# A change to a kernel

A Trainium2 kernel in raw Bass. Each change is traced through the code before it is run; then its result is given, and at the end why.

## The inputs

From the reference program:

~~~python
kernel_name = 'mk_prb_d1_jaxref_r8_32df17'
~~~

The reference program's inputs, by name, type and shape:

~~~text
L0_attn_x: float32 [8, 1024, 128]
L0_attn_W_off: float32 [128, 64]
L0_attn_b_off: float32 [64]
L0_attn_W_attn: float32 [128, 32]
L0_attn_b_attn: float32 [32]
L0_attn_W_out: float32 [128, 128]
L0_attn_b_out: float32 [128]
L0_ffn_router_w: float32 [8, 128]
L0_ffn_expert_bias: float32 [8]
L0_ffn_w1: float32 [8, 256, 128]
L0_ffn_w3: float32 [8, 256, 128]
L0_ffn_w2: float32 [8, 128, 256]
L0_ffn_sw1: float32 [2, 256, 128]
L0_ffn_sw3: float32 [2, 256, 128]
L0_ffn_sw2: float32 [2, 128, 256]
~~~

## The kernel

This version passes the check below. Parts that the changes do not touch are left out, as marked.

~~~python
from contextlib import ExitStack
import numpy as np
import concourse.bass as bass
from concourse import mybir
ALU = mybir.AluOpType
ACT = mybir.ActivationFunctionType
AX = mybir.AxisListType
F32 = mybir.dt.float32
F16 = mybir.dt.float16
I32 = mybir.dt.int32
I16 = mybir.dt.int16
U32 = mybir.dt.uint32
P = 128
BATCH, SEQ = 8, 1024
TOK = BATCH * SEQ
NT = TOK // P
BLK = 512
TPB = BLK // P
NB = TOK // BLK
HEADS, POINTS = 8, 4
HP = HEADS * POINTS
E, NSH, HID = 8, 2, 256
NE = E + NSH
NPAIR = E * (E - 1) // 2
PROJ = 2 * HP + E
NQ = 4
RING = 4
ROUTED = -(-((TOK + NPAIR * (P - 1)) // P) // RING) * RING
SLOTS = ROUTED * P
ROWW = 132
CWA, CWB, TOKW = 128, 129, 130
XS = 4096.0
WS = 64.0
EPS = 1e-5
LO16, HI16 = 16, 8
GRP = 8
# ... lines 37 to 42 stand in the diff
    ah = np.arange(HI16 * GRP)
    a_of, g_of = ah // GRP, ah % GRP
    ea, eb = np.array([(a, b) for a in range(E) for b in range(a + 1, E)]).T
# ... lines 46 to 66 left out
def past(t, k):
    return not isinstance(t, int) or t >= k
def pipeline(eng, total, unroll, peel, parts, begin=lambda g: None):
    last = max(lag for lag, _ in parts)
    for s in range(unroll * peel):
        if s % unroll == 0:
            begin(s // unroll)
        for lag, part in parts:
            if s >= lag:
                part((s - lag) // unroll, (s - lag) % unroll)
    if peel < total // unroll:
        with eng.Fori(peel, total // unroll) as g:
            begin(g)
            for r in range(unroll):
                for lag, part in parts:
                    part(g + (r - lag) // unroll, (r - lag) % unroll)
    for s in range(total, total + last):
        if s % unroll == 0:
            begin(s // unroll)
# ... lines 86 to 91 stand in the diff
            return ctx.enter_context(nc.sbuf_tensor(name, shape, dt))
        def sem(name):
            return ctx.enter_context(nc.semaphore(name))
        pAB = ctx.enter_context(nc.psum_tensor("pAB", [P, 4, 512], F32))
        pA, pB = pAB[:, 0:2, :], pAB[:, 2:4, :]
        pY = ctx.enter_context(nc.psum_tensor("pY", [P, 2, 512], F32))
        pV = ctx.enter_context(nc.psum_tensor("pV", [P, 2, 512], F32))
        base = sb("base", [P, NT, P], F32)
        rows = sb("rows", [P, NT, ROWW], I32)
# ... lines 101 to 104 left out
        proj = sb("proj", [P, NT, PROJ], F32)
# ... lines 106 to 109 left out
        csum = sb("csum", [P, P], F32)
        bo_raw = sb("bo_raw", [1, P], F32)
        bo = sb("bo", [P, 2, P], F16)
        units = sb("units", [P, 4, 512], F32)
        silu, hf = units[:, 0:2, :], units[:, 2:4, :]
        xs = units[:].rearrange("p r (j c) -> p r j c", j=TPB)
        h_hi = sb("h_hi", [P, 4, 512], F16)
        h_lo = sb("h_lo", [P, 4, 512], F16)
        c = {}
        hotT = sb("hotT", [P, 2, 8 * P], F16)
# ... lines 120 to 122 left out
        stats = sb("stats", [P, NT, 6], F32)
        st = sb("st", [P, 8, NT], F32)
        rt = sb("rt", [P, 12, NT], F32)
# ... lines 126 to 132 stand in the diff
        pair16 = sb("pair16", [P, NT], F16)
        seg = sb("seg", [P, 8, NPAIR], F32)
        seg16 = sb("seg16", [P, NPAIR], F16)
        segi = sb("segi", [P, 2, NPAIR], I32)
        slot = sb("slot", [P, NT], I32)
        tab16 = sb("tab16", [P, 2], F16)
# ... lines 139 to 155 stand in the diff
        xrT = xT[:, 0].rearrange("p s (r c) -> p (s r) c", c=2 * P)
        yt = sb("yt", [P, RING, P], F32)
        vscr = yt[:].rearrange("p (t r) c -> p t (r c)", t=2)
        tsel = yt[:].rearrange("p r c -> p (r c)").bitcast(F16).rearrange("p (g c) -> p g c", g=BATCH * 2)
# ... lines 160 to 165 left out
        pY16, pV16 = pY[:].bitcast(F16), pV[:].bitcast(F16)
# ... lines 167 to 171 left out
        pad_out = sem("pad_out")
        w_split_hi = sem("w_split_hi")
        w_split = sem("w_split")
# ... lines 175 to 190 left out
        scratch_free = sem("scratch_free")
        gap_ready = sem("gap_ready")
        gap_exp = sem("gap_exp")
        cw_ready = sem("cw_ready")
        seg_ready = sem("seg_ready")
        seg_done = sem("seg_done")
        slot_ready = sem("slot_ready")
        tab_ready = sem("tab_ready")
        tab_done = sem("tab_done")
        experts_ready = sem("experts_ready")
        logit_ready = sem("logit_ready")
        logit_exp = sem("logit_exp")
        tsel_ready = sem("tsel_ready")
        table_done = sem("table_done")
        table_ready = sem("table_ready")
        csum_done = sem("csum_done")
        sorted_in = sem("sorted_in")
        l1 = sem("l1")
        silu_done = sem("silu_done")
        hf_done = sem("hf_done")
        hi_done = sem("hi_done")
        lo_done = sem("lo_done")
        l2 = sem("l2")
        y_read = sem("y_read")
        hot_ready = sem("hot_ready")
        aw_ready = sem("aw_ready")
        hot_turned = sem("hot_turned")
# ... lines 218 to 223 stand in the diff
        d_meta = sem("d_meta")
        d_xt = sem("d_xt")
        d_l1 = sem("d_l1")
# ... lines 227 to 242 left out
        base_blk = base[:].rearrange("p (i j) c -> p i (j c)", j=TPB)
# ... lines 244 to 247 left out
        def _(sp):
            for q in range(NQ):
                sp.dma_start(base_blk[:, NB // NQ * q:NB // NQ * (q + 1), :],
                             x_blk[NB // NQ * q:NB // NQ * (q + 1)].rearrange("i p w -> p i w")).then_inc(x_in[q], 16)
            sp.wait_ge(const_in, 16 * n_const)
            sp.dma_start(sorted_rows.rearrange("(t p) w -> p t w", p=P),
                         c["pad_row"][:].unsqueeze(1).broadcast_to([P, ROUTED, ROWW])).then_inc(pad_out, 16)
            with sp.Fori(1, NE // 2) as g:
                for r in range(2):
# ... lines 257 to 262 stand in the diff
            with sp.Fori(1, ROUTED // RING) as g:
                for r in range(RING):
                    sp.wait_ge(d_turn, RING * g + (r + 1 - RING))
                    sp.wait_ge(d_meta, RING * g + (r + 1 - RING))
                    sp.dma_start(xr[:, r, :], sorted_tiles[bass.ds(RING * g + r, 1)].rearrange("o p w -> p (o w)")
                                 ).then_inc(d_in[r], 16)
            for r in range(RING):
                sp.wait_ge(d_out[r], 16 * (ROUTED // RING))
            for r in range(4):
                sp.dma_start(y_all[:, TPB * r:TPB * r + TPB, :], y_blk[r]).then_inc(y_in[r], 16)
# ... lines 273 to 278 left out
        def _(pe):
            pe.wait_ge(const_in, 16 * n_const)
            pe.matmul(pY[:, 1, 0:P], c["ones32"][:], wo[:], start=True, stop=True).then_inc(csum_done, 1)
            def turn(g, r):
# ... lines 283 to 291 left out
                mm.then_inc(turned, 1)
            def project(g, r):
# ... lines 294 to 297 left out
                for j in range(TPB):
                    for m, (s, w) in enumerate(((0, 0), (0, 1), (1, 0), (1, 1))):
                        mm = pe.matmul(pV[:, r % 2, j * PROJ:(j + 1) * PROJ],
                                       xT[:, bass.ds(i, 1), s, j * P:(j + 1) * P].rearrange("p o c -> p (o c)"),
                                       wp[:, w, :], start=(m == 0), stop=(m == 3))
# ... lines 303 to 321 stand in the diff
                    pe.wait_ge(hf_done, n - 1)
                xi = lambda s: xT[:, bass.ds(2 * b + u // 4, 1), s, :].rearrange("p o c -> p (o c)")
                for bank, col in ((pA, W1), (pB, W3)):
# ... lines 325 to 327 left out
                    mm = pe.matmul(bank[:, u % 2, :], wlo[:, x, w], xi(0), start=False, stop=True)
                mm.then_inc(l1, 1)
            def second_products(b, u):
                n, i, x, h = 8 * b + u, 2 * b + u // 4, (u // 2) % 2, u % 2
                w = slice(W2 + h * P, W2 + (h + 1) * P)
                if u % 4 == 0 and past(i, 2):
                    pe.wait_ge(y_read, i - 1)
                pe.wait_ge(lo_done, n + 1)
                for j in range(TPB):
                    o, t = pY[:, u // 4, j * P:(j + 1) * P], slice(j * P, (j + 1) * P)
                    if u % 4 == 0:
                        pe.matmul(o, c["ones"][:], bo[:, 0, :], start=(j == 0), stop=False, skip_group_check=True)
                        pe.matmul(o, c["ones"][:], bo[:, 1, :], start=False, stop=False, skip_group_check=True)
                    for m, (hid, wt) in enumerate(((h_hi, whi), (h_hi, wlo), (h_lo, whi))):
# ... lines 342 to 375 stand in the diff
                _, values = nc.values_load_multi_w_load_instructions(
                    experts[0:1, bass.ds(RING * g + RING - n, n), :].rearrange("p t k -> p (t k)"),
                    engines=(mybir.EngineType.PE,), min_val=NSH, max_val=NE - 1,
                    skip_runtime_bounds_check_because="the table's entries are NSH plus sums of steps between experts")
                pairs[:] = [None] * (2 * RING - n) + [values[2 * i:2 * i + 2] for i in range(n)]
            def r_turn(g, r):
                t = RING * g + r
                pe.wait_ge(d_in[r], 16 * (g + 1))
                for s in range(2):
                    mm = pe.transpose(pT16[:, s * P:(s + 1) * P], xr16[:, r, s * P:(s + 1) * P], c["ident"][:])
                mm.then_inc(d_turn, 1)
# ... lines 387 to 422 left out
        def _(act):
# ... lines 424 to 431 left out
            def split_high(g, r):
                act.wait_ge(w_in[r], 16 * (g + 1))
                nc.scalar.activation(whi[:, bass.ds(2 * g + r, 1), :].rearrange("p o c -> p (o c)"),
                                     wraw[:, r, :], ACT.Copy, scale=WS).then_inc(w_split_hi, 1)
            nc.scalar.activation(bo[0:1, 0, :], bo_raw[:], ACT.Copy, scale=WS).then_inc(wp_hi, 1)
            act.wait_ge(var_ready, 1)
            nc.scalar.activation(st[:, 5, :], st[:, 4, :], ACT.Sqrt).then_inc(root_ready, 1)
            def rows_high(g, r):
                i = 4 * g + r
                act.wait_ge(xs_ready, i + 1)
                nc.scalar.copy(rows16[:, bass.ds(TPB * i, TPB), 0:P], xs[:, r, :, :]).then_inc(rows_hi, 1)
            def turned_copy(g, r):
                i = 4 * g + r
                act.wait_ge(turned, i + 1)
# ... lines 446 to 462 stand in the diff
                if past(n, 2):
                    act.wait_ge(hf_done, n - 1)
                nc.scalar.activation(silu[:, u % 2, :], pA[:, u % 2, :], ACT.Silu,
                                     scale=1 / (XS * WS)).then_inc(silu_done, 1)
            def hi_unit(b, u):
                n = 8 * b + u
                act.wait_ge(hf_done, n + 1)
# ... lines 470 to 483 stand in the diff
                t = RING * g + r
                act.wait_ge(d_turn, t + 1)
                nc.scalar.copy(xrT[:, r, :], pT16).then_inc(d_xt, 1)
            def r_silu(g, r):
                t = RING * g + r
                act.wait_ge(d_l1, t + 1)
                nc.scalar.activation(silu[:, r % 2, :].rearrange("p (k c) -> p k c", k=2),
                                     pAB[:, 2 * (r % 2):2 * (r % 2) + 2, 0:HID], ACT.Silu,
                                     scale=1 / (XS * WS)).then_inc(d_silu, 1)
# ... lines 493 to 507 left out
        def _(pool):
            nc.gpsimd.memset(bo[:], 0.0).then_inc(bo_zero, 1)
            nc.gpsimd.memset(rows[:, :, 2 * P // 2:ROWW], 0).then_inc(meta_init, 1)
            pool.wait_ge(const_in, 16 * n_const)
            pool.wait_ge(meta_init, 1)
            nc.gpsimd.tensor_copy(rows[:, :, TOKW:TOKW + 1], c["token"][:].unsqueeze(2)).then_inc(meta_init, 1)
            def rows_low(g, r):
                i = 4 * g + r
                pool.wait_ge(rows_hi, i + 1)
                pool.sem_inc(pool_go, 1)
# ... lines 518 to 529 stand in the diff
            def r_lo(g, r):
                t = RING * g + r
                pool.wait_ge(d_hi, t + 1)
                pool.sem_inc(pool_go, 1)
                nc.gpsimd.tensor_tensor(h_lo[:, r % 2, :], hf[:, r % 2, :], h_hi[:, r % 2, :],
                                        ALU.subtract).then_inc(d_lo, 1)
            def r_scatter(g, r):
                pool.wait_ge(d_y, RING * g + r + 1)
                pool.sem_inc(pool_go, 1)
                pool.indirect_dma_start(y_rows, bass.IndirectOffsetOnAxis(ap=yidx[:, r:r + 1].bitcast(U32), axis=0),
                                        yt[:, r, :], None, bounds_check=TOK - 1, oob_is_err=False).then_inc(d_out[r], 16)
            pipeline(pool, ROUTED, RING, 2, [(2, r_lo), (4, r_scatter)])
        @block.vector
        def _(dve):
            v = nc.vector
            steps = [0]
            def then(ins):
                steps[0] += 1
                ins.then_inc(dv, 1)
                dve.wait_ge(dv, steps[0])
            def split_low(g, r):
                row = lambda a: a[:, bass.ds(2 * g + r, 1), :].rearrange("p o c -> p (o c)")
                dve.wait_ge(w_split_hi, 2 * g + r + 1)
                v.scalar_tensor_tensor(row(wlo), wraw[:, r, :], WS, row(whi), ALU.mult, ALU.subtract).then_inc(w_split, 1)
# ... lines 554 to 579 left out
            def normalise(g, r):
# ... lines 581 to 583 left out
                for j in range(TPB):
                    t = TPB * i + j
                    ins = v.tensor_scalar(xs[:, r, j, :], base[:, bass.ds(t, 1), :].rearrange("p o c -> p (o c)"),
                                          st[:, 0, bass.ds(t, 1)], st[:, 7, bass.ds(t, 1)], ALU.subtract, ALU.mult)
                ins.then_inc(xs_ready, 1)
            def read_projections(g, r):
                i = 4 * g + r
                dve.wait_ge(proj_done, i + 1)
                v.scalar_tensor_tensor(proj[:, bass.ds(TPB * i, TPB), :],
# ... lines 593 to 601 stand in the diff
            from_last = c["from_last"][:].unsqueeze(1).broadcast_to([P, NT, E])
            def largest(values, eq, score, out_max, out_rank):
                then(v.tensor_reduce(out_max, values, AX.X, ALU.max))
                then(v.tensor_tensor(eq, values, wide8(out_max), ALU.is_equal))
# ... lines 606 to 615 stand in the diff
            then(v.tensor_scalar(rt[:, 9, :], rt[:, 6, :], 0.5, 2.5, ALU.mult, ALU.add))
# ... lines 617 to 630 stand in the diff
            then(v.tensor_scalar(rt[:, 7, :], rt[:, 7, :], 1 / (XS * WS), None, ALU.mult))
            then(v.tensor_tensor(rt[:, 8, :], rt[:, 7, :], rt[:, 5, :], ALU.mult))
            then(v.tensor_tensor(rt[:, 9, :], rt[:, 7, :], rt[:, 8, :], ALU.subtract))
            then(v.tensor_tensor(rt[:, 10, :], rt[:, 1, :], rt[:, 3, :], ALU.is_gt))
            then(v.tensor_tensor(rt[:, 9, :], rt[:, 9, :], rt[:, 10, :], ALU.mult))
# ... lines 636 to 753 stand in the diff
                if past(RING * g + r, RING):
                    dve.wait_ge(d_y, RING * g + r - RING + 1)
                v.tensor_copy(meta[:, r, :], xr[:, r, CWA:CWA + 4]).then_inc(d_meta, 1)
            def r_hf(g, r):
# ... lines 758 to 760 left out
                for k in range(2):
                    ins = v.scalar_tensor_tensor(hf[:, r % 2, k * HID:(k + 1) * HID],
                                                 pAB[:, 2 * (r % 2) + k, HID:2 * HID], meta32[:, r, k:k + 1],
                                                 silu[:, r % 2, k * HID:(k + 1) * HID], ALU.mult, ALU.mult)
                ins.then_inc(d_hf, 1)
            def r_hT_lo(g, r):
                t = RING * g + r
                dve.wait_ge(d_hturn, t + 1)
                v.tensor_copy(h_lo[:, 2 + r % 2, :], pY16[:, 1, 0:512]).then_inc(d_hT_lo, 1)
            def r_y(g, r):
                t = RING * g + r
                dve.wait_ge(d_l2, t + 1)
                if past(t, RING):
# ... lines 774 to 781 stand in the diff
                    dve.wait_ge(y_in[r], 16 * (q + 1))
                    tiles = base[:, bass.ds(4 * (4 * q + r), TPB), :]
                    v.scalar_tensor_tensor(tiles, y_all[:, bass.ds(4 * (4 * q + r), TPB), :], 1 / WS, tiles,
                                           ALU.mult, ALU.add).then_inc(fin, 1)
# ... lines 786 to 807 left out
    sorted_rows = nc.dram_tensor("sorted_rows", [SLOTS, ROWW], I32, kind="Internal").ap()
# ... lines 809 to 814 left out
~~~

## The check

Each version is built for the chip and then run in the instruction-level simulator with its race detector on. The run must end, and the outputs must be finite and agree with the reference within bounds. A version can fail by a data race, a semaphore race, a deadlock, NaN or inf, wrong values, a read of memory that it has not written, or a refusal by the build. The simulator fills memory that was never written with NaN and refuses most reads of bytes that still belong to an earlier tile.

## Change 1, to the kernel above

~~~diff
--- before.py
+++ after.py
@@ -37,6 +37,11 @@
 NG = HP // GRP
 W1, W3, W2 = 0, HID, 2 * HID
 WCOL = 3 * HID
+UNITS = TOK // BLK * NSH * 2
+ROUND = 8
+ATT = 4
+APAIRS = NT // 2
+GAP_UNIT, SEG_UNIT, TAB_UNIT, TABLE_UNIT, LOGIT_UNIT, SCATTER_UNIT = 3, 7, 12, 14, 14, 12
 def constants():
     p = np.arange(P)
     b_of, h_of = p // GRP, p % GRP
@@ -86,6 +91,16 @@
         for lag, part in parts:
             if s - lag < total:
                 part((s - lag) // unroll, (s - lag) % unroll)
+def straight(lo, hi, parts):
+    for s in range(lo, hi):
+        for lag, part, first, last in parts:
+            if first <= s - lag < last:
+                part((s - lag) // ROUND, (s - lag) % ROUND)
+def rounds(eng, lo, hi, parts):
+    with eng.Fori(lo, hi) as g:
+        for u in range(ROUND):
+            for lag, part, _, _ in parts:
+                part(g + (u - lag) // ROUND, (u - lag) % ROUND)
 def layer_kernel(nc, x, wall, wproj, bproj, w_out, b_out, const, out, sorted_rows, y_rows):
     with ExitStack() as ctx:
         def sb(name, shape, dt):
@@ -126,7 +141,7 @@
         free_hi = whi[:, NSH:, :].rearrange("p e c -> p (e c)").bitcast(F32)
         free_lo = wlo[:, NSH:, :].rearrange("p e c -> p (e c)").bitcast(F32)
         r8 = free_hi[:, 0:4 * NT * E].rearrange("p (k t e) -> p k t e", k=4, t=NT)
-        scratch_a = units[:].rearrange("p u c -> p (u c)")
+        scratch_a = free_lo[:, 0:NT * HP]
         scratch_b = free_hi[:, 0:NT * HP]
         member_row = free_lo[:, NT * HP:].bitcast(F16)[:, 0:NPAIR * NT]
         member = member_row.rearrange("p (q t) -> p q t", q=NPAIR)
@@ -139,17 +154,19 @@
         tab_scr = sb("tab_scr", [P, 2, NPAIR], F32)
         tab_f = sb("tab_f", [P, 2], F32)
         experts = sb("experts", [1, P, 2], I32)
-        weight = sb("weight", [P, NT * HP], F32)
-        wmax = free_hi[:, NT * HP:].rearrange("p (k g) -> p k g", k=2)
-        fl16 = [a[:].rearrange("p u c -> p (u c)") for a in (h_hi, h_lo)]
+        hot = sb("hot", [P, 2, TPB, NG, LO16, GRP], F16)
+        aw = sb("aw", [P, 2, TPB, NG, HI16, GRP], F32)
+        hot_row, aw_row = (a[:].rearrange("p s t g b h -> p (s t g b h)") for a in (hot, aw))
+        wmax = aw_row[:, 0:2 * NT * HEADS].rearrange("p (k t h) -> p k t h", k=2, h=HEADS)
+        fl16 = [free_hi[:, NT * HP:].bitcast(F16), hot_row[:, 0:NT * HP]]
         idx = free_lo[:, NT * HP:].bitcast(I16)
-        ilo = sb("ilo", [P, NT * HP], I16)
-        ihi = sb("ihi", [P, NT * HP], I16)
+        offsets = proj[:, :, 0:HP]
+        weight = proj[:, :, HP:2 * HP]
+        proj_i16 = proj[:].bitcast(I16)
+        ilo, ihi = proj_i16[:, :, 0:HP], proj_i16[:, :, HP:2 * HP]
         table = sb("table", [P, BATCH, 2, HI16 * GRP], F16)
-        proj_row = proj[:].rearrange("p t c -> p (t c)")
-        hot = proj_row[:, 0:2048].bitcast(F16).rearrange("p (g b h) -> p g b h", b=LO16, h=GRP)
-        aw = proj_row[:, 2048:4096].rearrange("p (g a h) -> p g a h", a=HI16, h=GRP)
-        attn = sb("attn", [P, 8], F32)
+        attn = sb("attn", [P, 2, 8], F32)
+        attn_all = sb("attn_all", [P, NT], F32)
         xr = (wraw[:].rearrange("p r c -> p (r c)")[:, 0:RING * ROWW].bitcast(I32)
               .rearrange("p (r w) -> p r w", r=RING))
         meta = sb("meta", [P, RING, 4], I32)
@@ -218,6 +235,7 @@
         hotT_ready = sem("hotT_ready")
         v_done = sem("v_done")
         v_read = sem("v_read")
+        attn_saved = sem("attn_saved")
         attn_added = sem("attn_added")
         d_in = [sem(f"d_in{r}") for r in range(RING)]
         d_turn = sem("d_turn")
@@ -257,6 +275,7 @@
                     sp.wait_ge(w_split, 2 * g + r - 1)
                     sp.dma_start(wraw[:, r, :], wall[bass.ds(2 * g + r, 1)].rearrange("o p w -> p (o w)")
                                  ).then_inc(w_in[r], 16)
+            sp.wait_ge(w_split, NE)
             sp.wait_ge(sorted_in, 16 * NT)
             for r in range(RING):
                 sp.dma_start(xr[:, r, :], sorted_tiles[r]).then_inc(d_in[r], 16)
@@ -303,19 +322,24 @@
                 mm.then_inc(proj_done, 1)
             pe.wait_ge(small_split, 1)
             pipeline(pe, NB, 4, 4, [(0, turn), (1, project)])
-            pe.wait_ge(seg_ready, 1)
-            pe.matmul(pY[:, 0, 0:NPAIR], c["before"][:], seg16[:], start=True, stop=True)
-            pe.matmul(pY[:, 0, 32:32 + NPAIR], c["ones"][:], seg16[:], start=True, stop=True).then_inc(seg_done, 1)
-            pe.wait_ge(tab_ready, 1)
-            for k in range(2):
-                mm = pe.matmul(pY[0:1, 0, (k + 1) * P:(k + 2) * P], tab16[:, k:k + 1], c["ident"][:],
-                               start=True, stop=True)
-            mm.then_inc(tab_done, 1)
-            pe.wait_ge(tsel_ready, 1)
-            for k in range(2):
-                mm = pe.matmul(pV[:, k, :], c["low_sel"][:],
-                               tsel[:, 8 * k:8 * k + 8, :].rearrange("p b c -> p (b c)"), start=True, stop=True)
-            mm.then_inc(table_done, 1)
+            def routing_products(g, u):
+                n = ROUND * g + u
+                if n == SEG_UNIT:
+                    pe.wait_ge(seg_ready, 1)
+                    pe.matmul(pV[:, 0, 0:NPAIR], c["before"][:], seg16[:], start=True, stop=True)
+                    pe.matmul(pV[:, 0, 32:32 + NPAIR], c["ones"][:], seg16[:], start=True, stop=True).then_inc(seg_done, 1)
+                if n == TAB_UNIT:
+                    pe.wait_ge(tab_ready, 1)
+                    for k in range(2):
+                        mm = pe.matmul(pV[0:1, 0, (k + 1) * P:(k + 2) * P], tab16[:, k:k + 1], c["ident"][:],
+                                       start=True, stop=True)
+                    mm.then_inc(tab_done, 1)
+                if n == TABLE_UNIT:
+                    pe.wait_ge(tsel_ready, 1)
+                    for k in range(2):
+                        mm = pe.matmul(pV[:, k, :], c["low_sel"][:],
+                                       tsel[:, 8 * k:8 * k + 8, :].rearrange("p b c -> p (b c)"), start=True, stop=True)
+                    mm.then_inc(table_done, 1)
             def first_products(b, u):
                 n, x, h = 8 * b + u, (u // 2) % 2, u % 2
                 if past(n, 2):
@@ -342,34 +366,41 @@
                         mm = pe.matmul(o, hid[:, u % 4, t], wt[:, x, w], start=False,
                                        stop=(u % 4 == 3 and m == 2), skip_group_check=True)
                 mm.then_inc(l2, 1)
-            def attention(b, u):
-                r = u // 2
+            def turn_hot(g, u):
+                m = ROUND * (g - ATT) + u
                 if u % 2 == 0:
-                    if r == 0:
-                        pe.wait_ge(hot_ready, b + 1)
-                    if past(8 * b + u, 1):
-                        pe.wait_ge(hotT_ready, 4 * b + r)
-                    for k in range(8):
-                        mm = pe.transpose(pV16[:, 0, k * P:(k + 1) * P],
-                                          hot[:, 8 * r + k, :, :].rearrange("p b h -> p (b h)"), c["ident"][:])
-                    mm.then_inc(hot_turned, 1)
-                else:
-                    pe.wait_ge(hotT_ready, 4 * b + r + 1)
-                    if past(8 * b + u, 2):
-                        pe.wait_ge(v_read, 4 * b + r)
-                    for k in range(8):
-                        for s in range(2):
-                            mm = pe.matmul(pV[:, 1, k * 64:(k + 1) * 64], hotT[:, r % 2, k * P:(k + 1) * P],
-                                           table[:, bass.ds(b, 1), s, :].rearrange("p o c -> p (o c)"),
-                                           start=(s == 0), stop=(s == 1))
-                    mm.then_inc(v_done, 1)
-            pe.wait_ge(w_split, NE)
+                    pe.wait_ge(hot_ready, (ROUND // 2) * (g - ATT) + (u // 2 + 1))
+                if past(m, 1):
+                    pe.wait_ge(hotT_ready, m)
+                for k in range(2 * NG):
+                    mm = pe.transpose(pV16[:, 0, k * P:(k + 1) * P],
+                                      hot[:, (u // 2) % 2, 2 * (u % 2) + k // NG, k % NG].rearrange("p b h -> p (b h)"),
+                                      c["ident"][:])
+                mm.then_inc(hot_turned, 1)
+            def pick(g, u):
+                m = ROUND * (g - ATT) + u
+                pe.wait_ge(hotT_ready, m + 1)
+                if past(m, 1):
+                    pe.wait_ge(v_read, m)
+                for k in range(2 * NG):
+                    for s in range(2):
+                        mm = pe.matmul(pV[:, 1, k * 64:(k + 1) * 64], hotT[:, u % 2, k * P:(k + 1) * P],
+                                       table[:, bass.ds(2 * (g - ATT) + u // 4, 1), s, :].rearrange("p o c -> p (o c)"),
+                                       start=(s == 0), stop=(s == 1))
+                mm.then_inc(v_done, 1)
+            pe.wait_ge(w_split, NSH)
             pe.wait_ge(small_split, 2)
-            pe.wait_ge(experts_ready, 1)
+            shared = [(0, first_products, 0, UNITS), (3, second_products, 0, UNITS)]
+            routing = shared[:1] + [(0, routing_products, 0, UNITS)] + shared[1:]
+            both = shared[:1] + [(0, turn_hot, ROUND * ATT, UNITS), (1, pick, ROUND * ATT, UNITS)] + shared[1:]
+            straight(0, 2 * ROUND, routing)
+            rounds(pe, 2, ATT, shared)
             pe.wait_ge(table_ready, 1)
-            pipeline(pe, 4 * NB, 8, 1, [(0, first_products), (0, attention), (2, second_products)])
+            straight(ROUND * ATT, ROUND * (ATT + 1), both)
+            rounds(pe, ATT + 1, UNITS // ROUND, both)
+            straight(UNITS, UNITS + 3, both)
             pe.wait_ge(y_read, NB)
-            pe.wait_ge(v_read, 4 * BATCH)
+            pe.wait_ge(v_read, APAIRS)
             pairs = []
             def load_pairs(g):
                 n = 2 * RING if past(g, 1) else RING
@@ -446,17 +477,18 @@
                 for s, bank in enumerate((pA, pB)):
                     a = nc.scalar.copy(xT[:, bass.ds(i, 1), s, :].rearrange("p o c -> p (o c)"), bank[:, r % 2, :])
                 a.then_inc(xt_ready, 1)
-            pipeline(act, NB, 4, 4, [(0, rows_high), (2, turned_copy)])
-            for r in range(NSH):
-                split_high(0, r)
-            act.wait_ge(gap_ready, 1)
-            nc.scalar.activation(rt[:, 5, :], rt[:, 4, :], ACT.Exp).then_inc(gap_exp, 1)
-            act.wait_ge(logit_ready, 1)
-            nc.scalar.activation(weight[:], weight[:], ACT.Exp).then_inc(logit_exp, 1)
-            act.wait_ge(scratch_free, 1)
-            with act.Fori(1, NE // 2) as g:
-                for r in range(2):
-                    split_high(g, r)
+            def shared_high(g, r):
+                if g == 1 and r < NSH:
+                    split_high(0, r)
+            pipeline(act, NB, 4, 4, [(0, rows_high), (0, shared_high), (2, turned_copy)])
+            def exponentials(g, u):
+                n = ROUND * g + u
+                if n == GAP_UNIT:
+                    act.wait_ge(gap_ready, 1)
+                    nc.scalar.activation(rt[:, 5, :], rt[:, 4, :], ACT.Exp).then_inc(gap_exp, 1)
+                if n == LOGIT_UNIT:
+                    act.wait_ge(logit_ready, 1)
+                    nc.scalar.activation(weight, weight, ACT.Exp).then_inc(logit_exp, 1)
             def silu_unit(b, u):
                 n = 8 * b + u
                 act.wait_ge(l1, n + 1)
@@ -470,14 +502,24 @@
                 if past(n, 4):
                     act.wait_ge(l2, n - 3)
                 nc.scalar.copy(h_hi[:, u % 4, :], hf[:, u % 2, :]).then_inc(hi_done, 1)
-            def hot_copy(b, u):
-                if u % 2 == 0:
-                    r = u // 2
-                    act.wait_ge(hot_turned, 4 * b + r + 1)
-                    if past(8 * b + u, 3):
-                        act.wait_ge(v_done, 4 * b + r - 1)
-                    nc.scalar.copy(hotT[:, r % 2, :], pV16[:, 0, :]).then_inc(hotT_ready, 1)
-            pipeline(act, 4 * NB, 8, 1, [(0, silu_unit), (0, hot_copy), (1, hi_unit)])
+            def hot_copy(g, u):
+                m = ROUND * (g - ATT) + u
+                act.wait_ge(hot_turned, m + 1)
+                if past(m, 2):
+                    act.wait_ge(v_done, m - 1)
+                nc.scalar.copy(hotT[:, u % 2, :], pV16[:, 0, :]).then_inc(hotT_ready, 1)
+            def routed_high(g, u):
+                if u % 4 == 1:
+                    split_high(g - (ATT - 1), u // 4)
+            shared = [(0, silu_unit, 0, UNITS), (1, hi_unit, 0, UNITS)]
+            routing = shared[:1] + [(0, exponentials, 0, UNITS)] + shared[1:]
+            both = shared[:1] + [(0, hot_copy, ROUND * ATT, UNITS)] + shared[1:] + [(0, routed_high, ROUND * ATT, UNITS)]
+            straight(0, 2 * ROUND, routing)
+            rounds(act, 2, ATT, shared)
+            act.wait_ge(scratch_free, 1)
+            straight(ROUND * ATT, ROUND * (ATT + 1), both)
+            rounds(act, ATT + 1, UNITS // ROUND, both)
+            straight(UNITS, UNITS + 3, both)
             act.wait_ge(hf_done, 4 * NB)
             act.wait_ge(l2, 4 * NB)
             def r_xt(g, r):
@@ -518,12 +560,16 @@
                 nc.gpsimd.tensor_tensor(rows16[:, bass.ds(TPB * i, TPB), P:2 * P], xs[:, r, :, :],
                                         rows16[:, bass.ds(TPB * i, TPB), 0:P], ALU.subtract).then_inc(rows_lo, 1)
             pipeline(pool, NB, 4, 1, [(0, rows_low)])
-            pool.wait_ge(slot_ready, 1)
-            pool.wait_ge(cw_ready, 1)
-            pool.wait_ge(pad_out, 16)
-            for n in range(4 * NB):
-                pool.indirect_dma_start(sorted_rows, bass.IndirectOffsetOnAxis(ap=slot[:, n:n + 1].bitcast(U32), axis=0),
-                                        rows[:, n, :], None, bounds_check=SLOTS - 1).then_inc(sorted_in, 16)
+            rows_due = lambda n: max(0, n + 1 - SCATTER_UNIT) * NT // (UNITS - SCATTER_UNIT)
+            for n in range(UNITS):
+                if n == SCATTER_UNIT:
+                    pool.wait_ge(slot_ready, 1)
+                    pool.wait_ge(cw_ready, 1)
+                    pool.wait_ge(pad_out, 16)
+                for t in range(rows_due(n - 1), rows_due(n)):
+                    pool.indirect_dma_start(sorted_rows,
+                                            bass.IndirectOffsetOnAxis(ap=slot[:, t:t + 1].bitcast(U32), axis=0),
+                                            rows[:, t, :], None, bounds_check=SLOTS - 1).then_inc(sorted_in, 16)
                 pool.wait_ge(hi_done, n + 1)
                 nc.gpsimd.tensor_tensor(h_lo[:, n % 4, :], hf[:, n % 2, :], h_hi[:, n % 4, :],
                                         ALU.subtract).then_inc(lo_done, 1)
@@ -593,9 +639,29 @@
                                        pV[:, r % 2, 0:TPB * PROJ].rearrange("p (j c) -> p j c", c=PROJ), 1 / (XS * WS),
                                        bp[:].unsqueeze(1).broadcast_to([P, TPB, PROJ]),
                                        ALU.mult, ALU.add).then_inc(proj_read, 1)
-            pipeline(dve, NB, 4, 4, [(0, normalise), (3, read_projections)])
-            for r in range(NSH):
-                split_low(0, r)
+            def shared_low(g, r):
+                if g == 1 and r >= 4 - NSH:
+                    split_low(0, r - (4 - NSH))
+            pipeline(dve, NB, 4, 4, [(0, normalise), (0, shared_low), (3, read_projections)])
+            def hf_unit(b, u):
+                n = 8 * b + u
+                dve.wait_ge(silu_done, n + 1)
+                if past(n, 2):
+                    dve.wait_ge(lo_done, n - 1)
+                v.scalar_tensor_tensor(hf[:, u % 2, :], pB[:, u % 2, :], 1 / (XS * WS), silu[:, u % 2, :],
+                                       ALU.mult, ALU.mult).then_inc(hf_done, 1)
+            def add_shared(b, u):
+                if u % 4 != 3:
+                    return
+                i = 2 * b + u // 4
+                dve.wait_ge(l2, 4 * i + 4)
+                row = base_blk[:, bass.ds(i, 1), :].rearrange("p o w -> p (o w)")
+                v.scalar_tensor_tensor(row, pY[:, u // 4, :], 1 / WS, row, ALU.mult, ALU.add).then_inc(y_read, 1)
+            shared_parts = [(0, hf_unit, 0, UNITS), (4, add_shared, 0, UNITS)]
+            unit = [0]
+            def shared_unit():
+                straight(unit[0], unit[0] + 1, shared_parts)
+                unit[0] += 1
             dve.wait_ge(proj_read, NB)
             logits = proj[:, :, 2 * HP:PROJ]
             wide8 = lambda a: a.unsqueeze(2).broadcast_to([P, NT, E])
@@ -606,10 +672,13 @@
                 then(v.tensor_tensor(score, eq, from_last, ALU.mult))
                 then(v.tensor_reduce(out_rank, score, AX.X, ALU.max))
             largest(logits, r8[:, 0], r8[:, 1], rt[:, 0, :], rt[:, 1, :])
+            shared_unit()
             then(v.tensor_tensor(r8[:, 2], r8[:, 1], wide8(rt[:, 1, :]), ALU.is_equal))
             then(v.scalar_tensor_tensor(r8[:, 3], r8[:, 2], -1e30, logits, ALU.mult, ALU.add))
+            shared_unit()
             largest(r8[:, 3], r8[:, 0], r8[:, 1], rt[:, 2, :], rt[:, 3, :])
             v.tensor_tensor(rt[:, 4, :], rt[:, 2, :], rt[:, 0, :], ALU.subtract).then_inc(gap_ready, 1)
+            shared_unit()
             then(v.tensor_tensor(rt[:, 6, :], rt[:, 1, :], rt[:, 3, :], ALU.max))
             then(v.tensor_tensor(rt[:, 7, :], rt[:, 1, :], rt[:, 3, :], ALU.min))
             then(v.tensor_scalar(rt[:, 8, :], rt[:, 6, :], -1.0, float(E), ALU.mult, ALU.add))
@@ -617,14 +686,17 @@
             then(v.tensor_tensor(rt[:, 8, :], rt[:, 8, :], rt[:, 9, :], ALU.mult))
             then(v.tensor_tensor(rt[:, 8, :], rt[:, 8, :], rt[:, 7, :], ALU.subtract))
             then(v.tensor_scalar(pair16[:], rt[:, 8, :], E - 1.0, None, ALU.add))
+            shared_unit()
             scan, place = scratch_a[:, 0:NPAIR * NT], scratch_b[:, 0:NPAIR * NT]
             scan3, place3 = (a.rearrange("p (q t) -> p q t", q=NPAIR) for a in (scan, place))
             then(v.tensor_tensor(member, pair16[:].unsqueeze(1).broadcast_to([P, NPAIR, NT]),
                                  c["pair_ids"].rearrange("p (q t) -> p q t", q=NPAIR), ALU.is_equal))
+            shared_unit()
             then(v.tensor_tensor_scan(scan, member_row, member_row, 0.0, ALU.add, ALU.max))
             then(v.memset(seg[:, 0, :], 0.0))
             then(v.tensor_copy(seg[:, 0, 1:NPAIR], scan3[:, 0:NPAIR - 1, NT - 1]))
             v.tensor_tensor(seg16[:], scan3[:, :, NT - 1], seg[:, 0, :], ALU.subtract).then_inc(seg_ready, 1)
+            shared_unit()
             dve.wait_ge(gap_exp, 1)
             then(v.tensor_scalar(rt[:, 6, :], rt[:, 5, :], 1.0, None, ALU.add))
             then(v.reciprocal(rt[:, 7, :], rt[:, 6, :]))
@@ -636,118 +708,139 @@
             dve.wait_ge(meta_init, 2)
             then(v.tensor_tensor(rows32[:, :, CWA], rt[:, 8, :], rt[:, 9, :], ALU.add))
             v.tensor_tensor(rows32[:, :, CWB], rt[:, 7, :], rt[:, 9, :], ALU.subtract).then_inc(cw_ready, 1)
+            shared_unit()
+            assert unit[0] >= SEG_UNIT
             dve.wait_ge(seg_done, 1)
-            then(v.tensor_scalar(segi[:, 0, :], pY[:, 0, 32:32 + NPAIR], P - 1.0, None, ALU.add))
+            then(v.tensor_scalar(segi[:, 0, :], pV[:, 0, 32:32 + NPAIR], P - 1.0, None, ALU.add))
             then(v.tensor_scalar(segi[:, 1, :], segi[:, 0, :], 7, None, ALU.logical_shift_right))
             then(v.tensor_copy(seg[:, 1, :], segi[:, 1, :]))
             then(v.tensor_tensor_scan(seg[:, 2, :], seg[:, 1, :], seg[:, 1, :], 0.0, ALU.add, ALU.max))
             then(v.tensor_tensor(seg[:, 3, :], seg[:, 2, :], seg[:, 1, :], ALU.subtract))
-            then(v.scalar_tensor_tensor(seg[:, 4, :], seg[:, 3, :], float(P), pY[:, 0, 0:NPAIR], ALU.mult, ALU.add))
+            then(v.scalar_tensor_tensor(seg[:, 4, :], seg[:, 3, :], float(P), pV[:, 0, 0:NPAIR], ALU.mult, ALU.add))
             then(v.scalar_tensor_tensor(seg[:, 5, :], seg[:, 4, :], -1.0, seg[:, 0, :], ALU.add, ALU.subtract))
             then(v.tensor_tensor(place3, scan3, seg[:, 5, :].unsqueeze(2).broadcast_to([P, NPAIR, NT]), ALU.add))
+            shared_unit()
             then(v.tensor_tensor(place, place, member_row, ALU.mult))
+            shared_unit()
             then(v.tensor_reduce(rt[:, 11, :], place3.rearrange("p q t -> p t q"), AX.X, ALU.add))
             v.tensor_copy(slot[:], rt[:, 11, :]).then_inc(slot_ready, 1)
+            shared_unit()
             then(v.tensor_scalar(tab_scr[:, 0, :], seg[:, 3, :], c["part"][:], None, ALU.is_le))
             for k, name in enumerate(("pair_step_a", "pair_step_b")):
                 then(v.tensor_tensor_reduce(tab_scr[:, 1, :], tab_scr[:, 0, :], c[name][:], 1.0, 0.0,
                                             ALU.mult, ALU.add, tab_f[:, k:k + 1]))
             v.tensor_copy(tab16[:], tab_f[:]).then_inc(tab_ready, 1)
-            att = proj[:, :, HP:2 * HP].rearrange("p t (h k) -> p t h k", k=POINTS)
-            weight4 = weight[:].rearrange("p (t h k) -> p t h k", h=HEADS, k=POINTS)
-            weight3 = weight[:].rearrange("p (g k) -> p g k", k=POINTS)
-            then(v.tensor_reduce(wmax[:, 0, :].rearrange("p (t h) -> p t h", h=HEADS), att, AX.X, ALU.max))
-            v.tensor_tensor(weight4, att, wmax[:, 0, :].rearrange("p (t h) -> p t h", h=HEADS).unsqueeze(3)
-                            .broadcast_to([P, NT, HEADS, POINTS]), ALU.subtract).then_inc(logit_ready, 1)
-            dve.wait_ge(tab_done, 1)
-            v.tensor_scalar(experts[:].rearrange("p t k -> p k t"), pY[0:1, 0, P:3 * P].rearrange("p (k t) -> p k t", k=2), float(NSH), None,
-                            ALU.add).then_inc(experts_ready, 1)
-            clipped, size = scratch_a, scratch_b
-            whole = free_lo[:, 0:NT * HP].bitcast(I32)
-            then(v.tensor_scalar(clipped.rearrange("p (t k) -> p t k", k=HP), proj[:, :, 0:HP], 127.5, -128.0,
-                                 ALU.min, ALU.max))
-            then(v.scalar_tensor_tensor(size, clipped, -1.0, clipped, ALU.mult, ALU.max))
-            then(v.tensor_copy(whole, size))
-            then(v.scalar_tensor_tensor(fl16[0], whole, 0.0, size, ALU.add, ALU.is_gt))
-            then(v.tensor_tensor(fl16[1], whole, fl16[0], ALU.subtract))
-            then(v.tensor_scalar(fl16[0], fl16[1], -2.0, float(P), ALU.mult, ALU.add))
-            then(v.scalar_tensor_tensor(fl16[0], clipped, 0.0, fl16[0], ALU.is_lt, ALU.mult))
-            then(v.tensor_tensor(idx, fl16[1], fl16[0], ALU.add))
-            then(v.tensor_scalar(ilo[:], idx, LO16 - 1, None, ALU.bitwise_and))
-            then(v.tensor_scalar(ihi[:], idx, 4, HI16 - 1, ALU.logical_shift_right, ALU.bitwise_and))
-            dve.wait_ge(logit_exp, 1)
-            then(v.tensor_reduce(wmax[:, 1, :], weight3, AX.X, ALU.add))
-            then(v.reciprocal(wmax[:, 0, :], wmax[:, 1, :]))
-            then(v.tensor_tensor(weight3, weight3, wmax[:, 0, :].unsqueeze(2).broadcast_to([P, NT * HEADS, POINTS]),
-                                 ALU.mult))
-            v.memset(seg[:, 0, 0:1], 0.0).then_inc(scratch_free, 1)
             first_row = xT[:, 0:NB:2, :, 0].unsqueeze(3).broadcast_to([P, BATCH, 2, HI16 * GRP])
             mask = c["high_mask"][:].unsqueeze(1).unsqueeze(1).broadcast_to([P, BATCH, 2, HI16 * GRP])
             dve.wait_ge(xt_ready, NB)
-            v.tensor_tensor(tsel.rearrange("p (b s) c -> p b s c", s=2), mask, first_row, ALU.mult).then_inc(tsel_ready, 1)
-            with dve.Fori(1, NE // 2) as g:
-                for r in range(2):
-                    split_low(g, r)
+            then(v.tensor_tensor(tsel.rearrange("p (b s) c -> p b s c", s=2), mask, first_row, ALU.mult))
+            shared_unit()
+            weight4 = weight.rearrange("p t (h k) -> p t h k", k=POINTS)
+            wide4 = lambda a: a.unsqueeze(3).broadcast_to([P, NT, HEADS, POINTS])
+            then(v.tensor_reduce(wmax[:, 0], weight4, AX.X, ALU.max))
+            shared_unit()
+            assert unit[0] >= TAB_UNIT
+            dve.wait_ge(tab_done, 1)
+            then(v.tensor_scalar(experts[:].rearrange("p t k -> p k t"),
+                                 pV[0:1, 0, P:3 * P].rearrange("p (k t) -> p k t", k=2), float(NSH), None, ALU.add))
+            v.memset(seg[:, 0, 1:2], 0.0).then_inc(tsel_ready, 1)
+            v.tensor_tensor(weight4, weight4, wide4(wmax[:, 0]), ALU.subtract).then_inc(logit_ready, 1)
+            shared_unit()
+            size = scratch_b.rearrange("p (t k) -> p t k", k=HP)
+            whole = scratch_a.bitcast(I32).rearrange("p (t k) -> p t k", k=HP)
+            fl = [a.rearrange("p (t k) -> p t k", k=HP) for a in fl16]
+            idx3 = idx.rearrange("p (t k) -> p t k", k=HP)
+            then(v.tensor_scalar(offsets, offsets, 127.5, -128.0, ALU.min, ALU.max))
+            shared_unit()
+            assert unit[0] >= TABLE_UNIT
             dve.wait_ge(table_done, 1)
             same = c["same_gather"][:].unsqueeze(1).broadcast_to([P, 8, HI16 * GRP])
             for k in range(2):
                 ins = v.tensor_tensor(table[:, 4 * k:4 * k + 4].rearrange("p b s c -> p (b s) c"),
                                       pV[:, k, :].rearrange("p (g c) -> p g c", g=8), same, ALU.mult)
             ins.then_inc(table_ready, 1)
-            def one_hots(b, u):
-                if u:
-                    return
-                seg32 = lambda a: a[:, bass.ds(8 * HP * b, 8 * HP)].rearrange("p (g h) -> p g h", h=GRP)
-                if past(8 * b, 1):
-                    dve.wait_ge(v_done, 4 * b)
-                for k in range(LO16):
-                    ins = v.tensor_scalar(hot[:, :, k, :], seg32(ilo), float(k), None, ALU.is_equal)
-                ins.then_inc(hot_ready, 1)
-                for k in range(HI16):
-                    ins = v.scalar_tensor_tensor(aw[:, :, k, :], seg32(ihi), float(k), seg32(weight),
+            shared_unit()
+            then(v.scalar_tensor_tensor(size, offsets, -1.0, offsets, ALU.mult, ALU.max))
+            shared_unit()
+            then(v.tensor_copy(whole, size))
+            shared_unit()
+            then(v.scalar_tensor_tensor(fl[0], whole, 0.0, size, ALU.add, ALU.is_gt))
+            shared_unit()
+            then(v.tensor_tensor(fl[1], whole, fl[0], ALU.subtract))
+            shared_unit()
+            then(v.tensor_scalar(fl[0], fl[1], -2.0, float(P), ALU.mult, ALU.add))
+            then(v.scalar_tensor_tensor(fl[0], offsets, 0.0, fl[0], ALU.is_lt, ALU.mult))
+            shared_unit()
+            then(v.tensor_tensor(idx3, fl[1], fl[0], ALU.add))
+            shared_unit()
+            then(v.tensor_scalar(ilo, idx3, LO16 - 1, None, ALU.bitwise_and))
+            then(v.tensor_scalar(ihi, idx3, 4, HI16 - 1, ALU.logical_shift_right, ALU.bitwise_and))
+            shared_unit()
+            assert unit[0] >= LOGIT_UNIT
+            dve.wait_ge(logit_exp, 1)
+            then(v.tensor_reduce(wmax[:, 1], weight4, AX.X, ALU.add))
+            shared_unit()
+            then(v.reciprocal(wmax[:, 0], wmax[:, 1]))
+            shared_unit()
+            then(v.tensor_tensor(weight4, weight4, wide4(wmax[:, 0]), ALU.mult))
+            v.memset(seg[:, 0, 0:1], 0.0).then_inc(scratch_free, 1)
+            shared_unit()
+            def one_hot(g, u):
+                half = (ROUND // 2) * (g - ATT) + (u // 2 + 1)
+                if u % 2 == 0 and past(half, 2):
+                    dve.wait_ge(hot_turned, 2 * half - 2)
+                src = proj_i16[:, bass.ds(TPB * half, TPB), 0:HP].rearrange("p t (g h) -> p t g h", h=GRP)
+                for k in range(LO16 // 2 * (u % 2), LO16 // 2 * (u % 2 + 1)):
+                    ins = v.tensor_scalar(hot[:, (u // 2 + 1) % 2, :, :, k, :], src, float(k), None, ALU.is_equal)
+                if u % 2 == 1:
+                    ins.then_inc(hot_ready, 1)
+            def weighted_high(g, u):
+                half = (ROUND // 2) * (g - ATT) + (u // 2 + 1)
+                if u % 2 == 0 and past(half, 2):
+                    dve.wait_ge(v_read, 2 * half - 2)
+                tiles = bass.ds(TPB * half, TPB)
+                src = proj_i16[:, tiles, HP:2 * HP].rearrange("p t (g h) -> p t g h", h=GRP)
+                w = proj[:, tiles, HP:2 * HP].rearrange("p t (g h) -> p t g h", h=GRP)
+                for k in range(HI16 // 2 * (u % 2), HI16 // 2 * (u % 2 + 1)):
+                    ins = v.scalar_tensor_tensor(aw[:, (u // 2 + 1) % 2, :, :, k, :], src, float(k), w,
                                                  ALU.is_equal, ALU.mult)
-                ins.then_inc(aw_ready, 1)
-            def hf_unit(b, u):
-                n = 8 * b + u
-                dve.wait_ge(silu_done, n + 1)
-                if past(n, 2):
-                    dve.wait_ge(lo_done, n - 1)
-                v.scalar_tensor_tensor(hf[:, u % 2, :], pB[:, u % 2, :], 1 / (XS * WS), silu[:, u % 2, :],
-                                       ALU.mult, ALU.mult).then_inc(hf_done, 1)
-            def weigh(b, u):
+                if u % 2 == 1:
+                    ins.then_inc(aw_ready, 1)
+            def weigh(g, u):
+                m = ROUND * (g - ATT) + u
+                if u % 4 == 0 and past(m, 8):
+                    dve.wait_ge(attn_saved, 2 * (g - ATT) + (u // 4 - 1))
                 if u % 2 == 0:
-                    return
-                r = u // 2
-                if r == 0:
-                    dve.wait_ge(aw_ready, b + 1)
-                    if past(8 * b, 1):
-                        dve.wait_ge(attn_added, b)
-                dve.wait_ge(v_done, 4 * b + r + 1)
+                    dve.wait_ge(aw_ready, (ROUND // 2) * (g - ATT) + (u // 2 + 1))
+                dve.wait_ge(v_done, m + 1)
                 for t in range(2):
-                    k = 2 * r + t
                     ins = v.tensor_tensor_reduce(vscr[:, t, :], pV[:, 1, t * 256:(t + 1) * 256],
-                                                 aw[:, NG * k:NG * (k + 1), :, :].rearrange("p g a h -> p (g a h)"),
-                                                 1.0, 0.0, ALU.mult, ALU.add, attn[:, k:k + 1])
+                                                 aw[:, (u // 2) % 2, 2 * (u % 2) + t].rearrange("p g a h -> p (g a h)"),
+                                                 1.0, 0.0, ALU.mult, ALU.add,
+                                                 attn[:, u // 4, 2 * (u % 4) + t:2 * (u % 4) + t + 1])
                 ins.then_inc(v_read, 1)
-            def add_shared(b, u):
-                if u % 4 != 3:
-                    return
-                i = 2 * b + u // 4
-                dve.wait_ge(l2, 4 * i + 4)
-                if u == 7:
-                    dve.wait_ge(attn_added, b + 1)
-                row = base_blk[:, bass.ds(i, 1), :].rearrange("p o w -> p (o w)")
-                v.scalar_tensor_tensor(row, pY[:, u // 4, :], 1 / WS, row, ALU.mult, ALU.add).then_inc(y_read, 1)
-            def add_attention(b, u):
-                if u != 7:
-                    return
-                dve.wait_ge(v_read, 4 * b + 4)
-                dve.wait_ge(y_read, 2 * b + 1)
-                for k in range(8):
-                    row = base[:, bass.ds(8 * b + k, 1), :].rearrange("p o c -> p (o c)")
-                    ins = v.scalar_tensor_tensor(row, csum[:], attn[:, k:k + 1], row, ALU.mult, ALU.add)
-                ins.then_inc(attn_added, 1)
-            pipeline(dve, 4 * NB, 8, 1, [(0, one_hots), (0, hf_unit), (0, weigh), (2, add_shared), (0, add_attention)])
+            def keep_sums(g, u):
+                if u % 4 == 3:
+                    m = ROUND * (g - ATT) + u
+                    dve.wait_ge(v_read, m + 1)
+                    v.tensor_copy(attn_all[:, bass.ds(ROUND * (2 * (g - ATT) + u // 4), 8)],
+                                  attn[:, u // 4, :]).then_inc(attn_saved, 1)
+            def routed_low(g, u):
+                if u % 4 == 2:
+                    split_low(g - (ATT - 1), u // 4)
+            while unit[0] < ROUND * ATT - 2:
+                shared_unit()
+            for u in (ROUND - 2, ROUND - 1):
+                shared_unit()
+                one_hot(ATT - 1, u)
+                weighted_high(ATT - 1, u)
+            start, end = ROUND * ATT, UNITS
+            both = shared_parts[:1] + [(0, one_hot, start, end - 2), (0, weighted_high, start, end - 2),
+                                       (1, weigh, start, end), (1, keep_sums, start, end),
+                                       (0, routed_low, start, end)] + shared_parts[1:]
+            straight(start, start + ROUND, both)
+            rounds(dve, ATT + 1, UNITS // ROUND - 1, both)
+            straight(UNITS - ROUND, UNITS + 4, both)
             dve.wait_ge(lo_done, 4 * NB)
             def r_meta(g, r):
                 dve.wait_ge(d_in[r], 16 * (g + 1))
@@ -774,8 +867,22 @@
                     dve.wait_ge(d_out[r], 16 * g)
                 v.tensor_reduce(yt[:, r, :], pS.rearrange("p (s c) -> p c s", s=2), AX.X, ALU.add)
                 v.tensor_copy(yidx[:, r:r + 1], meta[:, r, 2:3]).then_inc(d_y, 1)
-            pipeline(dve, ROUTED, RING, 2, [(2, r_hf), (4, r_y), (3, r_hT_lo), (0, r_meta)])
-            dve.wait_ge(attn_added, BATCH)
+            def add_attention(tile):
+                row = base[:, bass.ds(tile, 1), :].rearrange("p o c -> p (o c)")
+                return v.scalar_tensor_tensor(row, csum[:], attn_all[:, bass.ds(tile, 1)], row, ALU.mult, ALU.add)
+            peel = 2
+            for_each = ROUTED // RING - peel
+            adds = NT // for_each
+            def r_attention(g, r):
+                if not isinstance(g, int) and r < adds:
+                    add_attention(adds * (g - peel) + r)
+            dve.wait_ge(y_read, NB)
+            dve.wait_ge(attn_saved, BATCH)
+            pipeline(dve, ROUTED, RING, peel, [(2, r_hf), (4, r_y), (3, r_hT_lo), (0, r_meta), (0, r_attention)])
+            for tile in range(adds * for_each, NT):
+                ins = add_attention(tile)
+            ins.then_inc(attn_added, 1)
+            dve.wait_ge(attn_added, 1)
             dve.wait_ge(y_read, NB)
             with dve.Fori(0, NB // 4) as q:
                 for r in range(4):
~~~

### Trace

1. Diff, in order.
 - Constants: UNITS = 16·2·2 = 64, ROUND 8, ATT 4, APAIRS 32, and the *_UNIT positions.
 - New `straight` and `rounds` drivers.
 - `scratch_a` moves from `units` to `free_lo`.
 - `weight`, `ilo`, `ihi` become views of `proj`. `hot` and `aw` become own tensors with two slots; `wmax` and `fl16[1]` alias them. `attn` gets two slots; `attn_all` is new.
 - Semaphore `attn_saved`; SP waits `w_split` NE.
 - PE: routing products move to pV inside units 7, 12, 14; new `turn_hot`, `pick`.
 - ACT: exponentials at units 3 and 14, `hot_copy`, `routed_high`.
 - Pool: scatters spread from unit 12.
 - DVE: shared units interleaved with routing; `one_hot`, `weighted_high`, `weigh`, `keep_sums`, `routed_low`; attention adds moved to the routed phase.

2. Sizes and views. `hot` has 2·4·4·16·8 = 4096 F16 elements = 8192 B and `aw` has 2048 F32 = 8192 B. Removed are `weight` (8192 B) and `ilo`, `ihi` (4096 B each). Net growth is about 288 B, for `attn` and `attn_all`. `free_hi` is 8·768 F16 = 3072 F32; `free_hi[:, 2048:]` gives 2048 F16, which fits `fl16[0]`. `wmax` takes 1024 of the 2048 F32 of `aw_row`. The scan needs 28·64 = 1792 of the 2048 in `scratch_a`, and `member_row` starts after that. Everything fits its view.

3. `proj` aliasing. A tile row has 72 F32 = 144 I16. `ilo` covers I16 0:32 and `ihi` 32:64, which are F32 columns 0:32, the old offsets. `weight` is F32 32:64. Does `ilo` destroy live offsets? The last reader of `offsets` is the `is_lt` operation, under `then`, and `ilo` is written after idx3. ACT's Exp touches only columns 32:64. Disjoint.

4. Routing products in pV. Could the seg matmul in pV bank 0 overwrite projections still unread? `seg_ready` comes after `dve.wait_ge(proj_read, NB)`, so they are read. Could the table matmul overwrite the tab values? DVE reads the tab values into `experts` with `then`, and only after that comes `v.memset(seg[:, 0, 1:2], 0.0).then_inc(tsel_ready, 1)`. Ordered.

5. Liveness of the early units. DVE puts `gap_ready` after units n=0,1. ACT at n=3 needs hf_done 2 for silu(3), then `gap_ready`: met. Units n=2..6 come before the `seg_done` wait, so hf_done reaches 7. PE's `first_products` at n=7 needs hf_done 6, then `seg_ready`, incremented before unit n=5. `slot_ready` comes after nine units, and Pool waits for it only at n=12. Before the `tab_done` wait there are twelve units; PE at n=12 needs hf_done 11. Before the `table_done` wait there are fourteen; PE at n=14 needs 13. `logit_ready` comes before unit n=12 of DVE, and ACT reaches it at n=14. None of these hangs.

6. Weights. DVE places `scratch_free` after about 24 units, and ACT waits for it before unit 32, so routed splits of `whi` rows 2.. follow the last scratch use. `split_high(g - 3, u // 4)` at g=4, u=1 takes row 2 and u=5 row 3; at g=7 rows 8 and 9. The `split_low` rows match. PE starts with `w_split` NSH = 2, the shared rows only.

7. First half of the one-hots. `one_hot(ATT - 1, 6)` and `(…, 7)` give half = 4·(-1) + 4 = 0, slot 0. `past(0, 2)` is false, so there is no wait. `hot_ready` and `aw_ready` become 1. These are emitted with DVE units 30 and 31.

8. Unit s=32 on DVE (g=4, u=0): hf_unit(32); one_hot half = 1, slot 1, no wait; weighted_high half 1, first part, no wait. `weigh` has lag 1 and first = 32: s - 1 = 31 is below 32, so it is skipped.

9. Unit s=33 (u=1): hf_unit(33); the second parts of half 1, so `hot_ready` = 2 and `aw_ready` = 2. Then `weigh` with index 32: m=0. It waits for aw_ready 1 and v_done 1, and increments `v_read` to 1. PE's pick(0) is at s=33 and needs hotT_ready 1, which ACT's hot_copy(0) gives. This passes.

10. Unit s=34 (g=4, u=2): hf_unit(34), then one_hot with half = 0 + (1 + 1) = 2. It waits `hot_turned` ≥ 2·2-2 = 2, that is m=0 and 1. PE turns m=1 at s=33 after hotT_ready 1. Met.

11. Next in the same s=34: `if u % 2 == 0 and past(half, 2): dve.wait_ge(v_read, 2 * half - 2)`. With half = 2 the wait is `v_read` ≥ 2. Who supplies the second increment? The only `then_inc(v_read, 1)` in the printed code is in `weigh`, once per m, and the final PE wait of APAIRS = 32 agrees with one per m. So far `v_read` = 1, from step 9. `weigh` for m=1 has index 33, so it is emitted at s=34. The list is `(0, weighted_high, …), (1, weigh, …)`, which puts it after `weighted_high` in that same trip.

12. Could the weigh of m=1 still run first? Both sit on the VectorE stream, and the Trainium skill's PSUM page states that the VectorE queue is strict FIFO; the wait is itself an instruction of that stream. The increment stands behind the wait. No other engine adds to `v_read`. DVE therefore stops with `v_read` at 1.

13. Is the number 2 perhaps one too many? Half 2 goes to slot (1+1)%2 = 0, the slot that half 0 filled, and half 0 is read by m=0 and m=1 (`aw[:, (u // 2) % 2, …]` with u=0,1). So the wait asks for exactly the readers of the slot, and the second of these is issued later. A middle trip has the same form: at g=5, u=0 half is 5 and the wait is 8, while the weighs issued before it are m=0..6, giving 7. The last, half 15 at s=60+, would ask 28 with 27 issued.

14. Spread of the stop. PE's pick(1) can finish after v_read 1; pick(2) waits v_read 2. ACT's silu_unit(36) or so waits on hf_done, which no longer grows; Pool waits on hi_done. SP waits on `w_split`. Nothing can release DVE.

15. Routed phase additions: 64 // (ROUTED // 4 - 2) tiles per trip go to `attn_all` and `base` on DVE, after `attn_saved` 8 and `y_read` 16. The remainder follows the loop. The output wait on `attn_added` is kept. This lies beyond the stop and is not reached.

16. Weighing. Sizes, aliases and the interleaved routing close at the lines quoted. The wait in `weighted_high` at unit 34 depends on an increment of the same in-order queue issued after it, on every schedule. No earlier fault was found, so the forecast is a run that stops without end there.

Verdict before the run: it deadlocks (chance of passing: 3 in 100).

### Result

The version deadlocked.

~~~text
DeadlockException: Deadlock detected!
simulate(): machine quiescent with 47 timeline(s) still parked — deadlock:
  core 0 I-1373: parked on SemWait { wait: SyncWait { sync_type: semaphore, id: 155, ant_name: Some("v_read"), wait_mode: sem_ge_imm, wait_value: Some(2), wait_reg: None }, receive_overhead_ns: 29 }
  core 0 I-3653: parked on SemWait {
~~~

## Trying a fix

Step 11 already found this: VectorE parks at `v_read` ≥ 2 in `weighted_high` at unit 34, ahead of the `weigh` of m=1 in the same trip. The wait value is exact, so `weigh` has to come first in `both`. The printed message is cut at I-3653.

~~~diff
--- before.py
+++ after.py
@@ -836,6 +836,6 @@
                 weighted_high(ATT - 1, u)
             start, end = ROUND * ATT, UNITS
-            both = shared_parts[:1] + [(0, one_hot, start, end - 2), (0, weighted_high, start, end - 2),
-                                       (1, weigh, start, end), (1, keep_sums, start, end),
+            both = shared_parts[:1] + [(0, one_hot, start, end - 2), (1, weigh, start, end),
+                                       (0, weighted_high, start, end - 2), (1, keep_sums, start, end),
                                        (0, routed_low, start, end)] + shared_parts[1:]
             straight(start, start + ROUND, both)
~~~

For half j, the wait at s=30+2j asks for 2j-2, and the weighs issued by then end with m=2j-3, exactly that count. `aw_ready` for m=2j still comes from s=31+2j, two units before its use, and `v_done` needs only one-hots of earlier units. No buffer or count changes. The risk is a fault hidden beyond unit 34, in the many aliases or the late `r_attention` adds; the printed ranges close (3·21 tiles plus one), so passing is likelier. Chance of passing: 77 in 100.

The patched version passed the check.

The run confirms that, in the simulator, issuing `weigh` ahead of `weighted_high` removes the stop and that no further fault follows; the patched version was not run on a chip. The patch cures the fault: the wait still covers both readers of the reused `aw` slot. It gives up only the chance for the `aw` fill to precede the `v_done` wait in a unit. The try's "has to come first in `both`" is too strict: `weigh` has only to stand ahead of `weighted_high`. By the code, `weigh` placed ahead of `one_hot` as well would also serve (not run).

## Why change 1 failed

The deciding rule is that a wait cannot be met by an increment issued later on the same in-order queue. The order comes from the code, and the strict FIFO of VectorE from the Trainium skill's PSUM page. Before the change no such wait existed: `one_hots` filled `aw` at u=0 of a block, after every `weigh` of the block before had been issued on VectorE. A chip would hang as well (not run).

The trace in hindsight. The forecast was right. Step 11 decided it, with step 12 closing the reordering doubt and step 13 showing that the wait value is correct for the slot.

Step 14 is false in "ACT's silu_unit(36) or so waits on hf_done". `silu_unit` for n=36 first waits for `l1` 37, while PE, parked in `pick` for m=2 at unit 35, has given only 36. Its `hf_done` need of 35 is already met by unit 34. Step 15 is false in that tiles "go to `attn_all`": `add_attention` only reads `attn_all` and writes `base`. Neither point touches the forecast.

The patched version, which differs only in the order of `both`, passed, so the doubts of steps 4 to 6 are settled for the simulator.

To carry over. When parts with different lags are interleaved on one in-order queue, run the first trip in which a buffer slot is reused. Where the part raising the slot's release semaphore is on that same queue, check that the increments which the wait counts are all issued before the wait.
